# Earlier first-window receiver rows: separate staging for the receiver table, one shared landing buffer, and receiver features for window 0 computed on chip

A Trainium2 kernel in raw Bass, reviewed for correctness before it was run.

## The reference

~~~python
import numpy as np
import jax
import jax.numpy as jnp
def _softmax(x, axis=-1):
    return jax.nn.softmax(x, axis=axis)
def _gelu(x):
    return jax.nn.gelu(x, approximate=True)
def _silu(x):
    return jax.nn.silu(x)
def _sigmoid(x):
    return jax.nn.sigmoid(x)
def _layernorm(x, axis=-1, eps=1e-05):
    m = jnp.mean(x, axis=axis, keepdims=True)
    v = jnp.var(x, axis=axis, keepdims=True)
    return (x - m) / jnp.sqrt(v + eps)
def _scatter_add(tgt, idx, src, axis=0):
    return tgt.at[idx].add(src)
def _segment_sum(src, seg, n):
    return jax.ops.segment_sum(src, seg, n)
kernel_name = 'mk_gnn_resnorm_d1_gnn_r8_60a69c'
def setup_inputs(seed: int=0):
    np.random.seed(seed)
    _w = jnp.asarray
    def _rec_inputs():
        import jax
        import jax.numpy as jnp
        _gk = jax.random.key(seed)
        x = -0.000202 + 1 * jax.random.normal(jax.random.fold_in(_gk, 1), (6250, 128), jnp.float32)
        _s = jax.random.randint(jax.random.fold_in(_gk, 2), (100000,), 0, 6250, jnp.int32)
        _d = jax.random.randint(jax.random.fold_in(_gk, 3), (100000,), 0, 6250, jnp.int32)
        _loop = jnp.arange(6250, dtype=jnp.int32)
        src = jnp.concatenate([_s, _d, _loop])
        dst = jnp.concatenate([_d, _s, _loop])
        _o = jnp.argsort(dst, stable=True)
        src = src[_o]
        dst = dst[_o]
        edge_attr_128 = -8.16379e-05 + 0.999858 * jax.random.normal(jax.random.fold_in(_gk, 12), (206250, 128), jnp.float32)
        return (x, src, dst, edge_attr_128)
    x, src, dst, edge_attr_128 = _rec_inputs()
    def _L0_gnn_setup():
        import jax, jax.numpy as jnp
        import numpy as np
        N_NODES = 6250
        N_EDGES = 100000
        D_FEAT = 128
        N_HEADS = 4
        HEAD_DIM = 32
        def mish(x):
            return x * jnp.tanh(jax.nn.softplus(x))
        key = jax.random.key(seed)
        ks = jax.random.split(key, 12)
        s = 1.0 / np.sqrt(D_FEAT)
        return {'nodes': jax.random.normal(ks[0], (N_NODES, D_FEAT), jnp.float32), 'edges': jax.random.normal(ks[1], (N_EDGES, D_FEAT), jnp.float32), 'Ws_k': jax.random.normal(ks[2], (D_FEAT, N_HEADS, HEAD_DIM), jnp.float32) * s, 'Ws_b': jnp.zeros((N_HEADS, HEAD_DIM), jnp.float32), 'Wr_k': jax.random.normal(ks[3], (D_FEAT, N_HEADS, HEAD_DIM), jnp.float32) * s, 'Wr_b': jnp.zeros((N_HEADS, HEAD_DIM), jnp.float32), 'We_k': jax.random.normal(ks[4], (D_FEAT, N_HEADS, HEAD_DIM), jnp.float32) * s, 'We_b': jnp.zeros((N_HEADS, HEAD_DIM), jnp.float32), 'attn_w': jax.random.normal(ks[5], (HEAD_DIM, 1), jnp.float32) / np.sqrt(HEAD_DIM), 'attn_b': jnp.zeros((1,), jnp.float32), 'senders': jax.random.randint(ks[6], (N_EDGES,), 0, N_NODES, jnp.int32), 'receivers': jax.random.randint(ks[7], (N_EDGES,), 0, N_NODES, jnp.int32)}
    _L0_gnn_all = _L0_gnn_setup()
    _L0_gnn_in = {k: v for k, v in _L0_gnn_all.items() if k in ('Ws_k', 'Ws_b', 'Wr_k', 'Wr_b', 'We_k', 'We_b', 'attn_w', 'attn_b')}
    del _L0_gnn_all
    return {'x': x, 'src': src, 'dst': dst, 'edge_attr_128': edge_attr_128, 'L0_gnn_Ws_k': _L0_gnn_in['Ws_k'], 'L0_gnn_Ws_b': _L0_gnn_in['Ws_b'], 'L0_gnn_Wr_k': _L0_gnn_in['Wr_k'], 'L0_gnn_Wr_b': _L0_gnn_in['Wr_b'], 'L0_gnn_We_k': _L0_gnn_in['We_k'], 'L0_gnn_We_b': _L0_gnn_in['We_b'], 'L0_gnn_attn_w': _L0_gnn_in['attn_w'], 'L0_gnn_attn_b': _L0_gnn_in['attn_b']}
def reference(x, src, dst, edge_attr_128, L0_gnn_Ws_k, L0_gnn_Ws_b, L0_gnn_Wr_k, L0_gnn_Wr_b, L0_gnn_We_k, L0_gnn_We_b, L0_gnn_attn_w, L0_gnn_attn_b):
    import jax
    import jax.numpy as jnp
    def _L0_gnn_ref(nodes, edges, Ws_k, Ws_b, Wr_k, Wr_b, We_k, We_b, attn_w, attn_b, senders, receivers):
        import jax, jax.numpy as jnp
        import numpy as np
        N_NODES = 6250
        N_EDGES = 100000
        D_FEAT = 128
        N_HEADS = 4
        HEAD_DIM = 32
        def mish(x):
            return x * jnp.tanh(jax.nn.softplus(x))
        n = nodes.shape[0]
        sent = jnp.einsum('ef,fhd->ehd', nodes[senders], Ws_k) + Ws_b
        e_att = sent + jnp.einsum('ef,fhd->ehd', edges, We_k) + We_b
        recv = jnp.einsum('ef,fhd->ehd', nodes[receivers], Wr_k) + Wr_b
        logits = jnp.einsum('ehd,do->eho', mish(e_att + recv), attn_w) + attn_b
        seg_max = jax.ops.segment_max(logits, receivers, num_segments=n)
        w = jnp.exp(logits - seg_max[receivers])
        denom = jax.ops.segment_sum(w, receivers, num_segments=n)
        w = w / denom[receivers]
        msg = (w * e_att).reshape(e_att.shape[0], N_HEADS * HEAD_DIM)
        out_nodes = jax.ops.segment_sum(msg, receivers, num_segments=n)
        return out_nodes
    x = _layernorm(x + _L0_gnn_ref(x, edge_attr_128, L0_gnn_Ws_k, L0_gnn_Ws_b, L0_gnn_Wr_k, L0_gnn_Wr_b, L0_gnn_We_k, L0_gnn_We_b, L0_gnn_attn_w, L0_gnn_attn_b, src, dst), axis=-1)
    return x
_drawn_inputs = setup_inputs
def setup_inputs(seed=0):
    import zlib
    import numpy as np
    out = dict(_drawn_inputs(seed))
    spreads = {'L0_gnn_Ws_b': (0.0, 0.1), 'L0_gnn_Wr_b': (0.0, 0.539), 'L0_gnn_We_b': (0.0, 0.1)}
    factors = {}
    for name, (base, spread) in spreads.items():
        noise = np.random.default_rng([zlib.crc32(name.encode()), seed]).standard_normal(out[name].shape)
        drawn = base * np.exp(spread * noise) if base else spread * noise
        out[name] = jnp.asarray(drawn.astype(out[name].dtype))
    for name, factor in factors.items():
        out[name] = (out[name] * factor).astype(out[name].dtype)
    return out
~~~

## The kernel before

This version passed the check below.

Parts that the change does not touch are left out, as marked.

~~~python
from contextlib import ExitStack
import concourse.bass as bass
from concourse import mybir
F32 = mybir.dt.float32
I32 = mybir.dt.int32
BF16 = mybir.dt.bfloat16
ALU = mybir.AluOpType
ACT = mybir.ActivationFunctionType
AX = mybir.AxisListType
P = 128
D = 128
H = 4
HD = D // H
T = 32
CAP = P * T
GT = 4
GROUPS = [(a, GT) for a in range(0, T, GT)]
NG = len(GROUPS)
ZC = D + H
NT = 4
GN = 125
FAR = 2.0 ** 100
TINY = 1e-30
EPS = 1e-5
PREP = 6
AHEAD = 4
SEG_A, SEG_B, SEG_C = 3, 3, 5
ENDS_READ = 2
SEG = SEG_A + SEG_B + SEG_C
FA = 9
FIN_READ = 5
FIN = FA + 1
MSG_NEXT = {4: [0, 1], 5: [2], 6: [3], 7: [4]}
MSG_LAST = {0: [5], 1: [6], 2: [7]}
SUM_NEXT = {5: [0], 6: [1], 7: [2, 3]}
SUM_LAST = {0: [4], 1: [5], 2: [6], 3: [7]}
NCONST = 3
NLATER = 3
VCONST = 12
IOTAS = 11
SEARCH = 3
FLAG = 3
X_LOADS = [(0, 4), (4, 12), (12, 24), (24, 36), (36, 50)]
TABLE_STORES = [(0, 16), (16, 32), (32, 44), (44, 50)]
XR_STORES = [(0, 28), (28, 50)]
ROW_PARTS = [(0, 112), (112, GN)]
LN2 = 0.6931471805599453
ZMAX = 20.0
def gat_kernel(nc, x, src, dst, edges, ws_k, ws_b, wr_k, wr_b, we_k, we_b, attn_w, attn_b, out):
    N = x.shape[0]
    E = edges.shape[0]
    W = -(-E // (CAP - 50))
    S = -(-E // W)
    M = CAP - S
    J = N // GN
    EP = E // GN
    assert N == J * GN and E == GN * EP and W % 2 == 1 and W > 6 and N > 2 * P
    assert X_LOADS[-1][1] == J and TABLE_STORES[-1][1] == J and XR_STORES[-1][1] == J
    BATCHES = [(a, min(GT, J - a)) for a in range(0, J, GT)]
    NB = len(BATCHES)
    ctx = ExitStack()
    with ctx:
        def sb(name, shape, dt=F32):
            return ctx.enter_context(nc.sbuf_tensor(name, shape, dt))
        def sem(name):
            return ctx.enter_context(nc.semaphore(name))
        xs_dram = nc.dram_tensor("xs_table", [N, D], F32).ap()
        xr_dram = nc.dram_tensor("xr_table", [N, D], F32).ap()
        max_dram = nc.dram_tensor("max_table", [N + GN, H], F32).ap()
        acc_dram = nc.dram_tensor("acc_table", [N + GN, ZC], F32).ap()
        z_dram = nc.dram_tensor("z_rows", [E, D], F32).ap()
        logit_dram = nc.dram_tensor("logit_rows", [E, H], F32).ap()
        edge_buf = sb("edge_buf", [P, 2, T, D])
        gath = sb("gath", [P, 2, T, D])
        Z = sb("Z", [P, 2, T * ZC])
        Zv = Z[:, :, :].rearrange("p b (t c) -> p b t c", c=ZC)
        onehot = sb("onehot", [P, 2, T * P])
        OHv = onehot[:, :, :].rearrange("p b (t n) -> p b t n", n=P)
        xT_all = sb("xT_all", [P, J, GN])
        xr_buf = sb("xr_buf", [P, 2, D])
        xr_in = sb("xr_in", [P, 2, D])
        tbuf = sb("tbuf", [P, NT, GT * D])
        edgeT = sb("edgeT", [P, 2, GT, P])
# ... lines 84 to 114 left out
        ident = sb("ident", [P, P])
        ident_half = sb("ident_half", [P, P], BF16)
        iota_i = sb("iota_i", [P, P], I32)
        iota_f = sb("iota_f", [P, P])
        we_sb = sb("we_sb", [P, D])
        ws_sb = sb("ws_sb", [P, D])
        wr_sb = sb("wr_sb", [P, D])
        bias_in = sb("bias_in", [GN, 2, D])
        bias_s = sb("bias_s", [GN, D])
        bias_r = sb("bias_r", [GN, D])
        attn_in = sb("attn_in", [P, HD])
        attn_bias = sb("attn_bias", [P, 1])
        c_one = sb("c_one", [P, 1])
        c_ln2 = sb("c_ln2", [P, 1])
        c_eps = sb("c_eps", [P, 1])
        c_zmax = sb("c_zmax", [P, 1])
        ones = sb("ones", [P, 1])
        x_in = sb("x_in", [P, 2, D])
        den = sb("den", [P, H])
# ... lines 134 to 143 left out
        next_first = sb("next_first", [GN, 1], I32)
        flag_f = sb("flag_f", [1, 1])
        flag_i = sb("flag_i", [1, 1], I32)
        g_small = sb("g_small", [GN, 64])
        g_index = sb("g_index", [GN, 1], I32)
        g_iota = sb("g_iota", [GN, 2], I32)
        g_down_i = sb("g_down_i", [GN, GN], I32)
        flatZ = Z[:, :, :].rearrange("p b f -> p (b f)")
        x_all = flatZ[0:GN, 0:J * D].rearrange("p (j d) -> p j d", d=D)
        xr_stage = x_all
        dst_all = flatZ[0:GN, J * D:J * D + EP].bitcast(I32)
        flatOH = onehot[:, :, :].rearrange("p b f -> p (b f)")
        xs_stage = flatOH[0:GN, 0:J * D].rearrange("p (j d) -> p j d", d=D)
        fall = gath[0:GN, 1, :, :].rearrange("p t d -> p (t d)")[:, 0:EP - 1]
        def ps(name, shape):
            return ctx.enter_context(nc.psum_tensor(name, shape, F32))
        ps_edgeT = ps("ps_edgeT", [P, GT, P])
        ps_onehotT = ps("ps_onehotT", [P, GT, P])
        ps_z = [ps(f"ps_z{i}", [P, GT, D]) for i in range(2)]
        ps_ratio = ps("ps_ratio", [P, GT * D])
        ps_sum = ps("ps_sum", [P, 512])
        ps_dve = ps("ps_dve", [P, 512])
        attn_row = ps_dve[:, 0:D]
# ... lines 167 to 178 left out
        s_dall = sem("s_dall")
        s_pool = sem("s_pool")
        s_vconst = sem("s_vconst")
        s_xT_ps = sem("s_xT_ps")
        s_xT = sem("s_xT")
        s_xs_ps = sem("s_xs_ps")
        s_xs = sem("s_xs")
        s_wr = sem("s_wr")
        s_table = sem("s_table")
        s_xrtable = sem("s_xrtable")
        s_base_in = sem("s_base_in")
        s_base = sem("s_base")
        s_base_ps = sem("s_base_ps")
        base_ready = sem("base_ready")
        s_shift = sem("s_shift")
        moved_ps = sem("moved_ps")
        s_search = sem("s_search")
        s_count = sem("s_count")
        s_row = sem("s_row")
# ... lines 198 to 264 left out
            window(1, 1, 0)
            with eng.Fori(1, W // 2) as i:
                window(i * 2, 0, i)
                window(i * 2 + 1, 1, i)
            window(W - 1, 0, W // 2)
            window(W, 1, W // 2)
            window(W + 1, 0, W // 2 + 1)
        GTILES = E // GN
        g_edge = edge_buf[0:GN, 0, 0, :]
        g_xs = gath[0:GN, 0, 0, :]
        g_xr = gath[0:GN, 0, 1, :]
        g_x = gath[0:GN, 0, 2, :]
        g_acc = gath[0:GN, 0, 3:5, :].rearrange("p t d -> p (t d)")[:, 0:ZC]
        g_new = gath[0:GN, 0, 5:7, :].rearrange("p t d -> p (t d)")[:, 0:ZC]
        g_z = Z[0:GN, 0, 0:D]
        g_msg = Z[0:GN, 0, D:D + ZC]
        g_t = tbuf[0:GN, 0, 0:D]
        g_edgeT = edgeT[:, 0, 0, 0:GN]
        g_same = OHv[0:GN, 0, 0, 0:GN]
        g_bar = OHv[0:GN, 0, 1, 0:GN]
        g_down = OHv[0:GN, 0, 2, 0:GN]
        g_rank = OHv[0:GN, 0, 3, 0:GN]
        g_dst_wide = OHv[0:GN, 0, 4, 0:GN]
# ... lines 288 to 304 left out
        KD = [21, 14, 10]
        KA = [5, 1, 2]
        KP = [3, 2, 0]
# ... lines 308 to 315 left out
        def general_sp(sp):
            past = lambda s, value: wait_apart(sp, s, value, past_sp)
            sp.wait_ge(g_made, 5)
            for w in range(J + 1):
                sp.dma_start(rows(max_dram, w), g_fill[:, 0:H]).then_inc(g_init, 16)
                sp.dma_start(rows(acc_dram, w), g_fill[:, H:H + ZC]).then_inc(g_init, 16)
            sp.wait_ge(g_init, 16 * (2 * J + 2))
            with sp.Fori(0, GTILES) as i:
                sp.dma_start(g_edge, rows(edges, i)).then_inc(g_load[0][0], 16)
                sp.dma_start(g_src, src[bass.ds(i * GN, GN)].unsqueeze(1)).then_inc(g_load[0][1], 16)
                sp.dma_start(g_dst, dst[bass.ds(i * GN, GN)].unsqueeze(1)).then_inc(g_load[0][2], 16)
                past(g_dve[0], i * KD[0] + KD[0])
                sp.dma_start(rows(z_dram, i), g_z).then_inc(g_store[0], 16)
# ... lines 329 to 331 left out
            with sp.Fori(0, GTILES) as i:
                sp.dma_start(g_z, rows(z_dram, i)).then_inc(g_load[1][0], 16)
                sp.dma_start(g_logit, rows(logit_dram, i)).then_inc(g_load[1][1], 16)
                sp.dma_start(g_dst, dst[bass.ds(i * GN, GN)].unsqueeze(1)).then_inc(g_load[1][2], 16)
                past(g_scat[1], i * 16 + 16)
            with sp.Fori(0, J) as i:
                sp.dma_start(g_acc, rows(acc_dram, i)).then_inc(g_load[2][0], 16)
                sp.dma_start(g_x, rows(x, i)).then_inc(g_load[2][1], 16)
                sp.dma_start(g_xr, rows(xr_dram, i)).then_inc(g_load[2][2], 16)
                past(g_dve[2], i * KD[2] + KD[2])
                sp.dma_start(rows(out, i), g_out).then_inc(g_store[2], 16)
                past(g_store[2], i * 16 + 16)
        def general_pool(pool):
            past = lambda s, value: wait_apart(pool, s, value, past_pool)
            at_rows = lambda index: bass.IndirectOffsetOnAxis(ap=index, axis=0)
            nc.gpsimd.iota(g_iota[:, 0:1], pattern=[[0, 1]], base=GN, channel_multiplier=-1).then_inc(g_made, 1)
            nc.gpsimd.iota(g_iota[:, 1:2], pattern=[[0, 1]], base=N, channel_multiplier=1).then_inc(g_made, 1)
            nc.gpsimd.iota(g_down_i[:, :], pattern=[[-1, GN]], base=GN, channel_multiplier=0).then_inc(g_made, 1)
            pool.wait_ge(g_init, 16 * (2 * J + 2))
            with pool.Fori(0, GTILES) as i:
                for landed in g_load[0][1:]:
                    past(landed, i * 16 + 16)
                for k, (to, table, index) in enumerate(((g_xs, xs_dram, g_src), (g_xr, xr_dram, g_dst),
                                                        (g_max, max_dram, g_dst))):
                    nc.gpsimd.indirect_dma_start(to, None, table, at_rows(index)).then_inc(g_gath[0][k], 16)
                past(g_dve[0], i * KD[0] + KD[0])
                nc.gpsimd.indirect_dma_start(max_dram, at_rows(g_index[:, :]), g_newmax, None)\
                    .then_inc(g_scat[0], 16)
            with pool.Fori(0, GTILES) as i:
                past(g_load[1][2], i * 16 + 16)
                for k, (to, table) in enumerate(((g_max, max_dram), (g_acc, acc_dram))):
                    nc.gpsimd.indirect_dma_start(to, None, table, at_rows(g_dst)).then_inc(g_gath[1][k], 16)
                past(g_dve[1], i * KD[1] + KD[1])
                nc.gpsimd.indirect_dma_start(acc_dram, at_rows(g_index[:, :]), g_new, None)\
                    .then_inc(g_scat[1], 16)
        def general_pe(pe):
            unit = ident[0:GN, 0:GN]
            with pe.Fori(0, GTILES) as i:
                pe.wait_ge(g_load[0][0], i * 16 + 16)
                nc.tensor.transpose(p_edge, g_edge, unit).then_inc(g_pe[0], 1)
                pe.wait_ge(g_act[0], i * KA[0] + 1)
                nc.tensor.matmul(p_z, g_edgeT, we_sb[:, :], start=True, stop=True).then_inc(g_pe[0], 1)
# ... lines 374 to 401 left out
        def general_dve(dve):
            V = nc.vector
# ... lines 404 to 425 left out
            V.memset(g_fill[:, 0:H], -FAR).then_inc(g_made, 1)
            V.memset(g_fill[:, H:H + ZC], 0.0).then_inc(g_made, 1)
            dve.wait_ge(g_made, 5)
            V.tensor_copy(g_self, g_iota[:, 0:1]).then_inc(g_made, 1)
# ... lines 430 to 458 left out
            with dve.Fori(0, GTILES) as i:
# ... lines 460 to 470 left out
                dve.wait_ge(g_act[1], i * KA[1] + 1)
                V.tensor_copy(g_msg[:, D:ZC], g_w).then_inc(past_w, 1)
                wait_apart(dve, past_w, i + 1, past_dve)
                step(V.tensor_tensor(heads(g_msg[:, 0:D]), heads(g_z), wide(g_w), ALU.mult))
# ... lines 475 to 495 left out
        def _(sp):
# ... lines 497 to 505 left out
                    sp.wait_ge(gath_landed[b][g], rounds * (16 * n))
                load_senders(b, start)
            def load_receiver_indices(b, start):
                sp.dma_start(dst_i[:, b, :], dst[bass.ds(start, CAP)].rearrange("(p t) -> p t", t=T))\
                    .then_inc(dst_landed[b], 16)
            def first_row(w):
                return sp.value_load(base_i[0:1, bass.ds(w, 1)], min_val=0, max_val=N - P)
            def load_receivers(b, row):
                sp.dma_start(xr_buf[:, b, :], xr_dram[bass.ds(row, P), :]).then_inc(xr_landed[b], 16)
            def load_own(b, row):
                sp.dma_start(xr_in[:, b, :], xr_dram[bass.ds(row, P), :]).then_inc(own_xr_landed[b], 16)
                sp.dma_start(x_in[:, b, :], x[bass.ds(row, P), :]).then_inc(x_landed[b], 16)
            def store(w, b, row):
                wait_apart(sp, fin, w * FIN + FIN, past_sp)
                wait_apart(sp, stored, w * 16 + 17, past_sp)
                sp.dma_start(out[bass.ds(row, P), :], y_out[:, b, :]).then_inc(stored, 16)
            def load(w, b, start):
                wait_apart(sp, edgeT_ps, at(w - 2, NG - 1), past_sp)
                load_edges(b, start)
                wait_apart(sp, z_ready, at(w - 2, NG - 1), past_sp)
                load_receivers(b, first_row(w))
                wait_apart(sp, prep, (w - 1) * PREP, past_sp)
# ... lines 528 to 531 left out
            sp.sem_inc(stored, 17)
            one_row = lambda v: v.rearrange("(o h) d -> o (h d)", o=1).to_broadcast([GN, D])
            sp.dma_start(ws_sb[:, :], ws_k.rearrange("f h d -> f (h d)")).then_inc(s_const, 16)
            for k, bias in enumerate((ws_b, we_b)):
                sp.dma_start(bias_in[:, k, :], one_row(bias)).then_inc(s_const, 16)
            xw = x.rearrange("(p j) d -> p j d", j=J)
            for c, (a, z) in enumerate(X_LOADS):
                for lo, hi in ROW_PARTS:
                    sp.dma_start(x_all[lo:hi, a:z, :], xw[lo:hi, a:z, :]).then_inc(s_xall[c], 16)
            def store_columns(table, stage, a, z, landed):
                tw = table.rearrange("(p j) d -> p j d", j=J)
                for lo, hi in ROW_PARTS:
                    sp.dma_start(tw[lo:hi, a:z, :], stage[lo:hi, a:z, :]).then_inc(landed, 16)
            for a, z in TABLE_STORES:
                sp.wait_ge(s_xs, -(-z // GT))
                store_columns(xs_dram, xs_stage, a, z, s_table)
                if a == 0:
                    load_edges(0, 0)
            by_part = dst.rearrange("(p j) -> p j", j=EP)
            sp.dma_start(dst_all, by_part).then_inc(s_dall, 16)
            sp.dma_start(next_first[0:GN - 1, :], by_part[1:GN, 0:1], allow_slow_non_contiguous=True)\
                .then_inc(s_dall, 16)
            sp.dma_start(next_first[GN - 1:GN, :], by_part[GN - 1:GN, EP - 1:EP], allow_slow_non_contiguous=True)\
                .then_inc(s_dall, 16)
            for a, z in XR_STORES:
                sp.wait_ge(s_xs, NB + -(-z // GT))
                store_columns(xr_dram, xr_stage, a, z, s_xrtable)
            sp.wait_ge(s_xrtable, 16 * 2 * len(XR_STORES))
            sp.wait_ge(s_base, 2)
            load_receivers(0, first_row(0))
            load_edges(1, S - M)
            load_senders(1, S - M)
            load_receiver_indices(1, S - M)
            load_receivers(1, first_row(1))
            load_own(0, first_row(0))
            load_own(1, first_row(1))
            next_senders(0, 1, 2 * S - M)
            load(2, 0, 2 * S - M)
            next_senders(1, 1, 3 * S - M)
            load(3, 1, 3 * S - M)
            next_senders(0, 2, 4 * S - M)
            finish(0, 0)
            with sp.Fori(2, W // 2 - 1) as i:
                load(i * 2, 0, i * (2 * S) - M)
# ... lines 576 to 595 left out
        def _(pool):
            nc.gpsimd.memset(ident[:, :], 0.0).then_inc(s_pool, 1)
            pool.wait_ge(s_pool, 1)
            nc.gpsimd.affine_select(out=ident[:, :], in_=ident[:, :], compare_op=ALU.not_equal, fill=1.0,
                                    base=0, pattern=[[-1, P]], channel_multiplier=1).then_inc(s_pool, 1)
            nc.gpsimd.iota(iota_i[:, :], pattern=[[1, P]], base=0, channel_multiplier=0).then_inc(s_pool, 1)
            nc.gpsimd.iota(iota_pi[:, :], pattern=[[0, 1]], base=0, channel_multiplier=1).then_inc(s_pool, 1)
            def gathers(w, b):
                for g, (a, n) in enumerate(GROUPS):
                    if not isinstance(w, int) or at(w, g) > AHEAD:
                        wait_apart(pool, z_ps, at(w, g) - AHEAD, past_pool)
                    for t in range(a, a + n):
                        nc.gpsimd.indirect_dma_start(
                            gath[:, b, t, :], None, xs_dram,
                            bass.IndirectOffsetOnAxis(ap=src_i[:, b, t:t + 1], axis=0))\
                            .then_inc(gath_landed[b][g], 16)
            pool.wait_ge(s_table, 16 * 2 * len(TABLE_STORES))
            pool.wait_ge(src_landed[0], 16)
            gathers(0, 0)
            pool.wait_ge(s_search, SEARCH)
            pool.wait_ge(src_landed[1], 16)
            gathers(1, 1)
            with pool.Fori(1, W // 2) as i:
                for b in range(2):
                    pool.wait_ge(src_landed[b], i * 16 + 16)
                    gathers(i * 2 + b, b)
            pool.wait_ge(src_landed[0], (W // 2) * 16 + 16)
            gathers(W - 1, 0)
            general(pool, general_pool)
        @block.tensor
        def _(pe):
            def turn_x(i):
                a, n = BATCHES[i]
                for c, (lo, hi) in enumerate(X_LOADS):
                    if a < hi and lo < a + n:
                        pe.wait_ge(s_xall[c], 32)
                wait(pe, s_xT, i - 1)
                for j in range(n):
                    tr = nc.tensor.transpose(xT_ps[i % 2][:, j, 0:GN], x_all[:, a + j, :], ident[0:GN, 0:GN])
# ... lines 635 to 642 left out
            pe.wait_ge(s_pool, 2)
            turn_x(0)
            pe.wait_ge(s_const, 16 * NCONST)
            for i in range(NB):
                if i + 1 < NB:
                    turn_x(i + 1)
                pe.wait_ge(s_xT, i + 1)
                times(i, i, ws_sb)
            pe.wait_ge(s_wr, 32)
            for i in range(NB):
                times(i, NB + i, wr_sb)
            pe.wait_ge(s_later, 16 * NLATER)
            pe.wait_ge(s_base, 2)
            nc.tensor.matmul(ps_ends[:, 0:W + 2], ones_row[:, :], base_row[:, :], start=True, stop=True)\
                .then_inc(s_base_ps, 1)
            def count_unsorted():
                pe.wait_ge(s_search, SEARCH)
                pe.wait_ge(base_ready, 1)
                nc.tensor.matmul(ps_ends[0:1, 64:66], ones[0:GN, 0:1], counts[:, :], start=True, stop=True)\
                    .then_inc(s_count, 1)
            def turn(w, b, k, g):
# ... lines 664 to 674 left out
                                             halves(OHv[:, b, a + j, :]), ident_half[:, :])
                tr.then_inc(onehotT_ps, 1)
            def products(w, b, k, g):
                a, n = GROUPS[g]
                q = g % 2
                pe.wait_ge(edgeT_ready, at(w, g))
                pe.wait_ge(onehotT_ready, at(w, g))
                wait(pe, z_ready, at(w, g) - 2)
                if g == 0:
                    pe.wait_ge(xr_landed[b], k * 16 + 16)
                for j in range(n):
                    nc.tensor.matmul(ps_z[q][:, j, :], edgeT[:, q, j, :], we_sb[:, :], start=True, stop=False)
                    mm = nc.tensor.matmul(ps_z[q][:, j, :], onehotT[:, q, j, :], xr_buf[:, b, :],
                                          start=False, stop=True)
                mm.then_inc(z_ps, 1)
            def sums(w, b, g):
                a, n = GROUPS[g]
                if g == 0:
                    wait(pe, fin, (w - 1) * FIN + FIN_READ)
# ... lines 694 to 710 left out
            def window(w, b, k):
                for g in range(NG):
# ... lines 713 to 725 left out
                    for m in SUM_NEXT.get(g, []) if there(w - 1) else []:
                        sums(w - 1, 1 - b, m)
            pe.wait_ge(s_xs, 2 * NB)
            turn(0, 0, 0, 0)
            turn(0, 0, 0, 1)
# ... lines 731 to 737 left out
        def _(act):
# ... lines 739 to 744 left out
                .then_inc(s_base_in, 16)
            act.dma_start(base_in[:, 0, W - 1:W], dst[(W - 1) * S:(W - 1) * S + 1].unsqueeze(0))\
                .then_inc(s_base_in, 16)
            act.dma_start(base_in[:, 1, 1:W - 1], at_window(S - M - 1, W - 2), allow_slow_non_contiguous=True)\
                .then_inc(s_base_in, 16)
            act.dma_start(base_in[:, 1, W - 1:W], dst[E - CAP - 1:E - CAP].unsqueeze(0)).then_inc(s_base_in, 16)
            for i, (a, n) in enumerate(BATCHES):
                act.wait_ge(s_xT_ps, i + 1)
                nc.scalar.copy(xT_all[:, a:a + n, :], xT_ps[i % 2][:, 0:n, 0:GN]).then_inc(s_xT, 1)
            act.dma_start(wr_sb[:, :], wr_k.rearrange("f h d -> f (h d)")).then_inc(s_wr, 16)
            act.dma_start(bias_r[:, :], one_row(wr_b)).then_inc(s_wr, 16)
            act.dma_start(we_sb[:, :], we_k.rearrange("f h d -> f (h d)")).then_inc(s_later, 16)
            act.dma_start(attn_in[:, :], attn_w.rearrange("d o -> o d").to_broadcast([P, HD])).then_inc(s_later, 16)
            act.wait_ge(s_vconst, 1)
            act.dma_start(attn_bias[:, :], attn_b.rearrange("(a b) -> a b", a=1).to_broadcast([P, 1]))\
                .then_inc(s_later, 16)
            act.wait_ge(s_vconst, VCONST)
            def copy_edgeT(w, b, g):
                n = GROUPS[g][1]
                q = g % 2
                act.wait_ge(edgeT_ps, at(w, g))
                wait(act, z_ps, at(w, g) - 2)
                nc.scalar.copy(edgeT[:, q, 0:n, :], ps_edgeT[:, 0:n, :]).then_inc(edgeT_ready, 1)
            def copy_onehotT(w, b, g):
                n = GROUPS[g][1]
# ... lines 770 to 774 left out
            def bound(w, b, g):
                a, n = GROUPS[g]
                act.wait_ge(z_ready, at(w, g))
                wait(act, logit_ready, at(w, g) - NT)
                tb = tbuf[:, g % NT, 0:n * D].rearrange("p (t d) -> p t d", d=D)
                nc.scalar.activation(tb, Zv[:, b, a:a + n, 0:D], ACT.Relu, bias=c_zmax[:, 0:1], scale=-1.0)\
                    .then_inc(bounded, 1)
            def ratio_step(w, g, k):
                tb = tbuf[:, g % NT, 0:GROUPS[g][1] * D]
                if k == 0:
                    act.wait_ge(bounded, at(w, g))
                    nc.scalar.activation(tb, tb, ACT.Exp, bias=c_zmax[:, 0:1], scale=-1.0).then_inc(exp_done, 1)
                elif k == 1:
                    act.wait_ge(exp_done, at(w, g))
                    nc.scalar.activation(tb, tb, ACT.Square, bias=c_one[:, 0:1]).then_inc(sq_done, 1)
                elif k == 2:
                    act.wait_ge(sq_done, at(w, g))
                    nc.scalar.activation(tb, tb, ACT.Ln, bias=c_one[:, 0:1]).then_inc(ln_done, 1)
                else:
                    act.wait_ge(ln_done, at(w, g))
# ... lines 795 to 808 left out
            def inverse_std(w):
                act.wait_ge(fin, w * FIN + FA)
                nc.scalar.activation(lnv[:, :], mv[:, 1:2], ACT.Ln, bias=c_eps[:, 0:1]).then_inc(rstd_step, 1)
                act.wait_ge(rstd_step, w * 2 + 1)
                nc.scalar.activation(rstd[:, :], lnv[:, :], ACT.Exp, scale=-0.5).then_inc(rstd_step, 1)
# ... lines 814 to 840 left out
        def _(dve):
# ... lines 842 to 851 left out
            nc.vector.tensor_copy(iota_p[:, :], iota_pi[:, :]).then_inc(s_vconst, 1)
            nc.vector.tensor_copy(ident_half[:, :], ident[:, :]).then_inc(s_vconst, 1)
            def row_steps(part):
                if part == 0:
# ... lines 856 to 882 left out
                .then_inc(s_vconst, 1)
            dve.wait_ge(s_vconst, VCONST)
            for done in range(2 * NB):
                a, n = BATCHES[done % NB]
                stage, bias = (xs_stage, bias_s) if done < NB else (xr_stage, bias_r)
                if done == NB:
                    dve.wait_ge(s_wr, 32)
                dve.wait_ge(s_xs_ps, done + 1)
                nc.vector.tensor_tensor(stage[:, a:a + n, :], xs_ps[done % 2][0:GN, 0:n, :],
                                        bias[:, :].unsqueeze(1).to_broadcast([GN, n, D]), ALU.add)\
                    .then_inc(s_xs, 1)
                if done == 0:
                    row_steps(0)
                elif done == 2:
                    row_steps(1)
                elif done == 4:
                    row_steps(2)
            dve.wait_ge(s_later, 16 * NLATER)
            nc.vector.tensor_copy(attn_row.rearrange("p (h d) -> p h d", h=H),
                                  attn_in[:, :].unsqueeze(1).to_broadcast([P, H, HD])).then_inc(prep_row, 1)
            dve.wait_ge(s_base_ps, 1)
            nc.vector.tensor_copy(base_f[:, :], ps_ends[:, 0:W + 2]).then_inc(base_ready, 1)
            dve.wait_ge(base_ready, 1)
            def look_for_unsorted():
                dve.wait_ge(s_dall, 48)
                nc.vector.tensor_tensor(fall, dst_all[:, 1:EP], dst_all[:, 0:EP - 1], ALU.is_lt).then_inc(s_search, 1)
                nc.vector.tensor_tensor(counts[:, 1:2], next_first[:, :], dst_all[:, EP - 1:EP], ALU.is_lt)\
                    .then_inc(s_search, 1)
                dve.wait_ge(s_search, 1)
                nc.vector.tensor_reduce(counts[:, 0:1], fall, AX.X, ALU.add).then_inc(s_search, 1)
            def raise_flag():
                dve.wait_ge(s_count, 1)
                nc.vector.tensor_copy(bad[:, 3 * W:3 * W + 2], ps_ends[0:1, 64:66]).then_inc(s_flag, 1)
                dve.wait_ge(s_flag, 1)
                nc.vector.tensor_reduce(flag_f[:, :], bad[:, :], AX.X, ALU.add).then_inc(s_flag, 1)
                dve.wait_ge(s_flag, 2)
                nc.vector.tensor_copy(flag_i[:, :], flag_f[:, :]).then_inc(s_flag, 1)
            def last_rows():
                delta, start = base_f[:, W:W + 1], base_f[:, W + 1:W + 2]
                nc.vector.tensor_scalar(iota_d[:, :], iota_f[:, :], iota_p[:, 0:1], None, ALU.subtract)\
                    .then_inc(s_shift, 1)
                nc.vector.tensor_scalar(early[:, :], iota_f[:, :], start, None, ALU.is_lt).then_inc(s_shift, 1)
                nc.vector.tensor_scalar(own[:, :], iota_p[:, :], start, None, ALU.is_ge).then_inc(s_shift, 1)
                dve.wait_ge(s_shift, 2)
                nc.vector.scalar_tensor_tensor(out=shift[:, :], in0=iota_d[:, :], scalar=delta, in1=early[:, :],
                                               op0=ALU.is_equal, op1=ALU.mult).then_inc(s_shift, 1)
            def prepare(w, b, k, part):
                base = w * PREP
                if part == 1:
                    dve.wait_ge(dst_landed[b], k * 16 + 16)
                    nc.vector.tensor_scalar(local[:, b, :], dst_i[:, b, :], base_f[:, bass.ds(w, 1)], None,
                                            ALU.subtract).then_inc(prep, 1)
                    nc.vector.tensor_scalar(far[:, b, :], dst_i[:, b, :], FAR, None, ALU.mult).then_inc(prep, 1)
                elif part == 2:
                    dve.wait_ge(prep, base + 2)
                    f = far[:, b, :].unsqueeze(1)
                    nc.vector.tensor_tensor(pen[:, b, 0:H * T].rearrange("p (h t) -> p h t", t=T)[:, :, 1:T],
                                            f[:, :, 0:T - 1].to_broadcast([P, H, T - 1]),
                                            f[:, :, 1:T].to_broadcast([P, H, T - 1]), ALU.subtract).then_inc(prep, 1)
                    nc.vector.tensor_scalar(pen_head[:, b, :], far[:, b, :], far[:, b, 0:1], -1.0, ALU.subtract,
                                            ALU.mult).then_inc(prep, 1)
                    nc.vector.tensor_scalar(pen_tail[:, b, :], far[:, b, :], far[:, b, T - 1:T], None,
                                            ALU.subtract).then_inc(prep, 1)
                    nc.vector.tensor_copy(far_ends[:, b, :, :],
                                          far[:, b, 0:T:T - 1].unsqueeze(2).to_broadcast([P, 2, H])).then_inc(prep, 1)
            def one_hots(w, b, g):
                a, n = GROUPS[g]
                wait(dve, sum_ready, at(w - 2, g))
                dve.wait_ge(prep, w * PREP + 1)
                nc.vector.tensor_tensor(OHv[:, b, a:a + n, :],
                                        iota_f[:, :].unsqueeze(1).to_broadcast([P, n, P]),
                                        local[:, b, a:a + n].unsqueeze(2).to_broadcast([P, n, P]),
                                        ALU.is_equal).then_inc(onehot_ready, 1)
            def add_gathered(w, b, k, g):
                a, n = GROUPS[g]
                dve.wait_ge(z_ps, at(w, g))
                if g == 0 and not there(w - 1):
                    dve.wait_ge(s_xrtable, 16 * 2 * len(XR_STORES))
                dve.wait_ge(gath_landed[b][g], k * (16 * n) + 16 * n)
                nc.vector.tensor_tensor(Zv[:, b, a:a + n, 0:D], ps_z[g % 2][:, 0:n, :],
                                        gath[:, b, a:a + n, :], ALU.add).then_inc(z_ready, 1)
            def mish(w, b, g):
                a, n = GROUPS[g]
                dve.wait_ge(ratio_ready, at(w, g))
                tb = tbuf[:, g % NT, 0:n * D].rearrange("p (t d) -> p t d", d=D)
                ratio = ps_ratio[:, 0:n * D].rearrange("p (t d) -> p t d", d=D)
                nc.vector.scalar_tensor_tensor(out=tb, in0=ratio, scalar=1.0, in1=Zv[:, b, a:a + n, 0:D],
                                               op0=ALU.subtract, op1=ALU.mult, reverse0=True)\
                    .then_inc(mish_ready, 1)
            def score(w, b, g):
# ... lines 973 to 975 left out
                row = attn_row.unsqueeze(1)
                nc.vector.tensor_tensor(tb, tb, row.to_broadcast([P, n, D]), ALU.mult).then_inc(scored, 1)
            def reduce_heads(w, b, g):
                a, n = GROUPS[g]
# ... lines 980 to 983 left out
            def maxima_in_partitions(w, b):
# ... lines 985 to 988 left out
                dve.wait_ge(logit_ready, at(w, NG - 1))
                nc.vector.tensor_scalar(lg, lg, attn_bias[:, 0:1], None, ALU.add).then_inc(seg, 1)
                dve.wait_ge(seg, base + 1)
                nc.vector.tensor_tensor_scan(run_, pen[:, b, 0:H * T], lg, 0.0, ALU.add, ALU.max).then_inc(seg, 1)
                dve.wait_ge(seg, base + 2)
                nc.vector.tensor_tensor_scan(row_[:, ::-1], pen[:, b, 1:H * T + 1][:, ::-1], run_[:, ::-1], 0.0,
                                             ALU.add, ALU.max).then_inc(seg, 1)
            def maxima_over_partitions(w):
                base = w * SEG + SEG_A
# ... lines 998 to 1006 left out
                nc.vector.tensor_tensor_scan(item_max[:, ::-1], item_pen[:, 1:2 * P + 1][:, ::-1],
                                             item_run[:, ::-1], 0.0, ALU.add, ALU.max).then_inc(seg, 1)
            def subtract_maxima(w, b, part):
                base = w * SEG + SEG_A + SEG_B
                if part == 0:
                    dve.wait_ge(back_ps, w + 1)
                    for k, pens in enumerate((pen_head, pen_tail)):
                        nc.vector.tensor_tensor(ends_max[:, k, :, :],
                                                pens[:, b, :].unsqueeze(1).to_broadcast([P, H, T]),
                                                ps_ends[:, k * H:(k + 1) * H].unsqueeze(2).to_broadcast([P, H, T]),
                                                ALU.add).then_inc(seg, 1)
                elif part == 1:
                    dve.wait_ge(seg, base + 2)
# ... lines 1020 to 1029 left out
            def weights_near(w, b):
                dve.wait_ge(w_ready, w + 1)
                nc.vector.tensor_copy(weight, Zv[:, b, :, D:ZC]).then_inc(w_near, 1)
            def messages(w, b, g):
                a, n = GROUPS[g]
# ... lines 1035 to 1038 left out
            def attended(w, b, k, part):
# ... lines 1040 to 1042 left out
                if part == 0:
                    dve.wait_ge(sum_ready, at(w, NG - 1))
                    nc.vector.tensor_scalar(den[:, :], ps_sum[:, D:ZC], TINY, None, ALU.max).then_inc(fin, 1)
                    nc.vector.tensor_scalar(has[:, :], ps_sum[:, D:ZC], 0.0, None, ALU.is_gt).then_inc(fin, 1)
                elif part == 1:
                    dve.wait_ge(fin, base + 2)
                    nc.vector.reciprocal(rden[:, :], den[:, :]).then_inc(fin, 1)
                    dve.wait_ge(own_xr_landed[b], k * 16 + 16)
                    nc.vector.tensor_tensor(heads(rcv[:, :]), heads(xr_in[:, b, :]), wide(has[:, :]), ALU.mult)\
                        .then_inc(fin, 1)
# ... lines 1053 to 1141 left out
_INS = ["x", "src", "dst", "edge_attr_128", "L0_gnn_Ws_k", "L0_gnn_Ws_b", "L0_gnn_Wr_k", "L0_gnn_Wr_b",
        "L0_gnn_We_k", "L0_gnn_We_b", "L0_gnn_attn_w", "L0_gnn_attn_b"]
def kernel(**inputs):
# ... lines 1145 to 1150 left out
    for name in _INS:
        a = _np.ascontiguousarray(inputs[name])
        arrays[f"in_{name}_dram"] = a
        args.append(nc.dram_tensor(f"in_{name}_dram", a.shape, _mybir.dt.from_np(a.dtype), kind="ExternalInput").ap())
    shape = tuple(inputs["x"].shape)
    args.append(nc.dram_tensor("out_0_dram", shape, _mybir.dt.float32, kind="ExternalOutput").ap())
# ... lines 1157 to 1160 left out
~~~

## The change

The change takes the round trip through the receiver table out of the start of the first window. The receiver stage moves out of `Z` into the half of a new shared `landing` buffer that the first window does not use, so window 0 can write `Z` without waiting for the table stores. The first 128 rows of `x` are loaded directly, transposed on the tensor engine, multiplied by `wr_sb` and biased into `xr_buf[:, 0, :]`, which replaces the first receiver load. Waits for the table stores move to where the late halves of `landing` are reused.

~~~diff
--- before.py
+++ after.py
@@ -54,8 +54,9 @@
     M = CAP - S
     J = N // GN
     EP = E // GN
     assert N == J * GN and E == GN * EP and W % 2 == 1 and W > 6 and N > 2 * P
+    assert J * D + EP - 1 <= 2 * T * D
     assert X_LOADS[-1][1] == J and TABLE_STORES[-1][1] == J and XR_STORES[-1][1] == J
     BATCHES = [(a, min(GT, J - a)) for a in range(0, J, GT)]
     NB = len(BATCHES)
     ctx = ExitStack()
@@ -69,10 +70,11 @@
         max_dram = nc.dram_tensor("max_table", [N + GN, H], F32).ap()
         acc_dram = nc.dram_tensor("acc_table", [N + GN, ZC], F32).ap()
         z_dram = nc.dram_tensor("z_rows", [E, D], F32).ap()
         logit_dram = nc.dram_tensor("logit_rows", [E, H], F32).ap()
-        edge_buf = sb("edge_buf", [P, 2, T, D])
-        gath = sb("gath", [P, 2, T, D])
+        landing = sb("landing", [P, 4, T, D])
+        edge_buf = landing[:, 0:2, :, :]
+        gath = [landing[:, 3, :, :], landing[:, 2, :, :]]
         Z = sb("Z", [P, 2, T * ZC])
         Zv = Z[:, :, :].rearrange("p b (t c) -> p b t c", c=ZC)
         onehot = sb("onehot", [P, 2, T * P])
         OHv = onehot[:, :, :].rearrange("p b (t n) -> p b t n", n=P)
@@ -120,9 +122,10 @@
         ws_sb = sb("ws_sb", [P, D])
         wr_sb = sb("wr_sb", [P, D])
         bias_in = sb("bias_in", [GN, 2, D])
         bias_s = sb("bias_s", [GN, D])
-        bias_r = sb("bias_r", [GN, D])
+        bias_r = sb("bias_r", [P, D])
+        x_firstT = sb("x_firstT", [P, P])
         attn_in = sb("attn_in", [P, HD])
         attn_bias = sb("attn_bias", [P, 1])
         c_one = sb("c_one", [P, 1])
         c_ln2 = sb("c_ln2", [P, 1])
@@ -149,13 +152,14 @@
         g_iota = sb("g_iota", [GN, 2], I32)
         g_down_i = sb("g_down_i", [GN, GN], I32)
         flatZ = Z[:, :, :].rearrange("p b f -> p (b f)")
         x_all = flatZ[0:GN, 0:J * D].rearrange("p (j d) -> p j d", d=D)
-        xr_stage = x_all
+        flat_late = landing[:, 1:3, :, :].rearrange("p b t d -> p (b t d)")
+        xr_stage = flat_late[0:GN, 0:J * D].rearrange("p (j d) -> p j d", d=D)
         dst_all = flatZ[0:GN, J * D:J * D + EP].bitcast(I32)
         flatOH = onehot[:, :, :].rearrange("p b f -> p (b f)")
         xs_stage = flatOH[0:GN, 0:J * D].rearrange("p (j d) -> p j d", d=D)
-        fall = gath[0:GN, 1, :, :].rearrange("p t d -> p (t d)")[:, 0:EP - 1]
+        fall = flat_late[0:GN, 2 * T * D - (EP - 1):2 * T * D]
         def ps(name, shape):
             return ctx.enter_context(nc.psum_tensor(name, shape, F32))
         ps_edgeT = ps("ps_edgeT", [P, GT, P])
         ps_onehotT = ps("ps_onehotT", [P, GT, P])
@@ -184,8 +188,11 @@
         s_xs_ps = sem("s_xs_ps")
         s_xs = sem("s_xs")
         s_wr = sem("s_wr")
         s_table = sem("s_table")
+        s_first_ps = sem("s_first_ps")
+        s_first_T = sem("s_first_T")
+        s_first_xr = sem("s_first_xr")
         s_xrtable = sem("s_xrtable")
         s_base_in = sem("s_base_in")
         s_base = sem("s_base")
         s_base_ps = sem("s_base_ps")
@@ -270,13 +277,13 @@
             window(W, 1, W // 2)
             window(W + 1, 0, W // 2 + 1)
         GTILES = E // GN
         g_edge = edge_buf[0:GN, 0, 0, :]
-        g_xs = gath[0:GN, 0, 0, :]
-        g_xr = gath[0:GN, 0, 1, :]
-        g_x = gath[0:GN, 0, 2, :]
-        g_acc = gath[0:GN, 0, 3:5, :].rearrange("p t d -> p (t d)")[:, 0:ZC]
-        g_new = gath[0:GN, 0, 5:7, :].rearrange("p t d -> p (t d)")[:, 0:ZC]
+        g_xs = gath[0][0:GN, 0, :]
+        g_xr = gath[0][0:GN, 1, :]
+        g_x = gath[0][0:GN, 2, :]
+        g_acc = gath[0][0:GN, 3:5, :].rearrange("p t d -> p (t d)")[:, 0:ZC]
+        g_new = gath[0][0:GN, 5:7, :].rearrange("p t d -> p (t d)")[:, 0:ZC]
         g_z = Z[0:GN, 0, 0:D]
         g_msg = Z[0:GN, 0, D:D + ZC]
         g_t = tbuf[0:GN, 0, 0:D]
         g_edgeT = edgeT[:, 0, 0, 0:GN]
@@ -511,10 +518,12 @@
             def first_row(w):
                 return sp.value_load(base_i[0:1, bass.ds(w, 1)], min_val=0, max_val=N - P)
             def load_receivers(b, row):
                 sp.dma_start(xr_buf[:, b, :], xr_dram[bass.ds(row, P), :]).then_inc(xr_landed[b], 16)
+            def load_own_receivers(b, row):
+                sp.dma_start(xr_in[:, b, :], xr_dram[bass.ds(row, P), :]).then_inc(own_xr_landed[b], 16)
             def load_own(b, row):
-                sp.dma_start(xr_in[:, b, :], xr_dram[bass.ds(row, P), :]).then_inc(own_xr_landed[b], 16)
+                load_own_receivers(b, row)
                 sp.dma_start(x_in[:, b, :], x[bass.ds(row, P), :]).then_inc(x_landed[b], 16)
             def store(w, b, row):
                 wait_apart(sp, fin, w * FIN + FIN, past_sp)
                 wait_apart(sp, stored, w * 16 + 17, past_sp)
@@ -537,8 +546,9 @@
             xw = x.rearrange("(p j) d -> p j d", j=J)
             for c, (a, z) in enumerate(X_LOADS):
                 for lo, hi in ROW_PARTS:
                     sp.dma_start(x_all[lo:hi, a:z, :], xw[lo:hi, a:z, :]).then_inc(s_xall[c], 16)
+            sp.dma_start(x_in[:, 0, :], x[0:P, :]).then_inc(x_landed[0], 16)
             def store_columns(table, stage, a, z, landed):
                 tw = table.rearrange("(p j) d -> p j d", j=J)
                 for lo, hi in ROW_PARTS:
                     sp.dma_start(tw[lo:hi, a:z, :], stage[lo:hi, a:z, :]).then_inc(landed, 16)
@@ -557,14 +567,13 @@
                 sp.wait_ge(s_xs, NB + -(-z // GT))
                 store_columns(xr_dram, xr_stage, a, z, s_xrtable)
             sp.wait_ge(s_xrtable, 16 * 2 * len(XR_STORES))
             sp.wait_ge(s_base, 2)
-            load_receivers(0, first_row(0))
             load_edges(1, S - M)
             load_senders(1, S - M)
             load_receiver_indices(1, S - M)
             load_receivers(1, first_row(1))
-            load_own(0, first_row(0))
+            load_own_receivers(0, first_row(0))
             load_own(1, first_row(1))
             next_senders(0, 1, 2 * S - M)
             load(2, 0, 2 * S - M)
             next_senders(1, 1, 3 * S - M)
@@ -605,15 +614,16 @@
                     if not isinstance(w, int) or at(w, g) > AHEAD:
                         wait_apart(pool, z_ps, at(w, g) - AHEAD, past_pool)
                     for t in range(a, a + n):
                         nc.gpsimd.indirect_dma_start(
-                            gath[:, b, t, :], None, xs_dram,
+                            gath[b][:, t, :], None, xs_dram,
                             bass.IndirectOffsetOnAxis(ap=src_i[:, b, t:t + 1], axis=0))\
                             .then_inc(gath_landed[b][g], 16)
             pool.wait_ge(s_table, 16 * 2 * len(TABLE_STORES))
             pool.wait_ge(src_landed[0], 16)
             gathers(0, 0)
             pool.wait_ge(s_search, SEARCH)
+            pool.wait_ge(s_xrtable, 16 * 2 * len(XR_STORES))
             pool.wait_ge(src_landed[1], 16)
             gathers(1, 1)
             with pool.Fori(1, W // 2) as i:
                 for b in range(2):
@@ -648,10 +658,16 @@
                     turn_x(i + 1)
                 pe.wait_ge(s_xT, i + 1)
                 times(i, i, ws_sb)
             pe.wait_ge(s_wr, 32)
+            pe.wait_ge(x_landed[0], 16)
+            pe.wait_ge(s_xT, NB)
+            nc.tensor.transpose(xT_ps[NB % 2][:, 0, :], x_in[:, 0, :], ident[:, :]).then_inc(s_first_ps, 1)
             for i in range(NB):
                 times(i, NB + i, wr_sb)
+            pe.wait_ge(s_first_T, 1)
+            nc.tensor.matmul(ps_sum[:, 0:D], x_firstT[:, :], wr_sb[:, :], start=True, stop=True)\
+                .then_inc(s_first_ps, 1)
             pe.wait_ge(s_later, 16 * NLATER)
             pe.wait_ge(s_base, 2)
             nc.tensor.matmul(ps_ends[:, 0:W + 2], ones_row[:, :], base_row[:, :], start=True, stop=True)\
                 .then_inc(s_base_ps, 1)
@@ -680,9 +696,12 @@
                 pe.wait_ge(edgeT_ready, at(w, g))
                 pe.wait_ge(onehotT_ready, at(w, g))
                 wait(pe, z_ready, at(w, g) - 2)
                 if g == 0:
-                    pe.wait_ge(xr_landed[b], k * 16 + 16)
+                    if not there(w - 1):
+                        pe.wait_ge(s_first_xr, 1)
+                    else:
+                        pe.wait_ge(xr_landed[b], k * 16 + (16 if b else 0))
                 for j in range(n):
                     nc.tensor.matmul(ps_z[q][:, j, :], edgeT[:, q, j, :], we_sb[:, :], start=True, stop=False)
                     mm = nc.tensor.matmul(ps_z[q][:, j, :], onehotT[:, q, j, :], xr_buf[:, b, :],
                                           start=False, stop=True)
@@ -750,10 +769,12 @@
             act.dma_start(base_in[:, 1, W - 1:W], dst[E - CAP - 1:E - CAP].unsqueeze(0)).then_inc(s_base_in, 16)
             for i, (a, n) in enumerate(BATCHES):
                 act.wait_ge(s_xT_ps, i + 1)
                 nc.scalar.copy(xT_all[:, a:a + n, :], xT_ps[i % 2][:, 0:n, 0:GN]).then_inc(s_xT, 1)
+            act.wait_ge(s_first_ps, 1)
+            nc.scalar.copy(x_firstT[:, :], xT_ps[NB % 2][:, 0, :]).then_inc(s_first_T, 1)
             act.dma_start(wr_sb[:, :], wr_k.rearrange("f h d -> f (h d)")).then_inc(s_wr, 16)
-            act.dma_start(bias_r[:, :], one_row(wr_b)).then_inc(s_wr, 16)
+            act.dma_start(bias_r[:, :], wr_b.rearrange("(o h) d -> o (h d)", o=1).to_broadcast([P, D])).then_inc(s_wr, 16)
             act.dma_start(we_sb[:, :], we_k.rearrange("f h d -> f (h d)")).then_inc(s_later, 16)
             act.dma_start(attn_in[:, :], attn_w.rearrange("d o -> o d").to_broadcast([P, HD])).then_inc(s_later, 16)
             act.wait_ge(s_vconst, 1)
             act.dma_start(attn_bias[:, :], attn_b.rearrange("(a b) -> a b", a=1).to_broadcast([P, 1]))\
@@ -888,16 +909,18 @@
                 if done == NB:
                     dve.wait_ge(s_wr, 32)
                 dve.wait_ge(s_xs_ps, done + 1)
                 nc.vector.tensor_tensor(stage[:, a:a + n, :], xs_ps[done % 2][0:GN, 0:n, :],
-                                        bias[:, :].unsqueeze(1).to_broadcast([GN, n, D]), ALU.add)\
+                                        bias[0:GN, :].unsqueeze(1).to_broadcast([GN, n, D]), ALU.add)\
                     .then_inc(s_xs, 1)
                 if done == 0:
                     row_steps(0)
                 elif done == 2:
                     row_steps(1)
                 elif done == 4:
                     row_steps(2)
+            dve.wait_ge(s_first_ps, 2)
+            nc.vector.tensor_tensor(xr_buf[:, 0, :], ps_sum[:, 0:D], bias_r[:, :], ALU.add).then_inc(s_first_xr, 1)
             dve.wait_ge(s_later, 16 * NLATER)
             nc.vector.tensor_copy(attn_row.rearrange("p (h d) -> p h d", h=H),
                                   attn_in[:, :].unsqueeze(1).to_broadcast([P, H, HD])).then_inc(prep_row, 1)
             dve.wait_ge(s_base_ps, 1)
@@ -955,13 +978,11 @@
                                         ALU.is_equal).then_inc(onehot_ready, 1)
             def add_gathered(w, b, k, g):
                 a, n = GROUPS[g]
                 dve.wait_ge(z_ps, at(w, g))
-                if g == 0 and not there(w - 1):
-                    dve.wait_ge(s_xrtable, 16 * 2 * len(XR_STORES))
                 dve.wait_ge(gath_landed[b][g], k * (16 * n) + 16 * n)
                 nc.vector.tensor_tensor(Zv[:, b, a:a + n, 0:D], ps_z[g % 2][:, 0:n, :],
-                                        gath[:, b, a:a + n, :], ALU.add).then_inc(z_ready, 1)
+                                        gath[b][:, a:a + n, :], ALU.add).then_inc(z_ready, 1)
             def mish(w, b, g):
                 a, n = GROUPS[g]
                 dve.wait_ge(ratio_ready, at(w, g))
                 tb = tbuf[:, g % NT, 0:n * D].rearrange("p (t d) -> p t d", d=D)
~~~

## The check

The check is the build for the chip, then a run in the instruction-level simulator with its race detector on. The run must end, and the outputs must be finite and agree with the reference within bounds. The ways it can end:

A. it passes
B. a data race: two accesses to the same memory (SBUF, PSUM or DRAM) that nothing orders, a PSUM bank conflict among them
C. a semaphore race: a wait that different increments can meet, or an increment or clear that is not ordered with a wait and can change what the wait sees
D. deadlock or hang: instructions wait on each other for ever, whether the build finds the cycle, the simulator stops, or the run times out
E. NaN or inf turns up in an output or on the way
F. wrong values: finite, but they differ from the reference by more than the check allows
G. a read of memory that was never written or still holds another tile's data, or an access out of bounds
H. the build refuses the kernel: no space, an operand or instruction that the hardware rules do not allow, or a check of the builder such as low-precision accumulation
I. the chip stops the program with an error

## The review, before the run

Numbers used: N=6250, E=206250, W=51, S=4045, M=51, J=50, EP=1650, NB=13.

**Startup order between PE and ACT (least trusted).** The new PE sequence is `pe.wait_ge(s_wr, 32)`, then `pe.wait_ge(x_landed[0], 16)`, `pe.wait_ge(s_xT, NB)`, and only then the transpose with `.then_inc(s_first_ps, 1)`.
- `s_wr` gets its 32 from two DMAs on the ACT queue, `wr_sb` and `bias_r`, 16 each. The same threshold of 32 on DVE agrees that there are no other contributions.
- On ACT the new lines `act.wait_ge(s_first_ps, 1)` and the copy into `x_firstT` stand before both of those `dma_start` calls. ACT runs its stream in order, so it does not issue them until `s_first_ps` reaches 1.
- The first increment of `s_first_ps` is the transpose. The second is the `ps_sum` matmul, which comes later on PE.
- So PE needs `s_wr` = 32 before it raises `s_first_ps`, and ACT needs `s_first_ps` = 1 before it starts the DMAs that raise `s_wr`. Both counts stay at 0.

Before the change, ACT went straight from the 13 `xT_all` copies to the two DMAs, so the PE wait was harmless. No other increment shown breaks the cycle.

State at the stall:
- PE has finished 13 `times(i, i, ws_sb)`.
- DVE has done 13 `s_xs` increments and stops at `if done == NB: dve.wait_ge(s_wr, 32)`.
- SP stores the sender table, issues the `dst_all` loads, then stops at `s_xs >= NB + 7` for the first `XR_STORES` entry.
- Pool can finish `gathers(0, 0)` and stops at `s_search >= 3`, because DVE has not reached the search.

No engine can move. This is not a rare interleaving: it happens on every run.

**Shared landing buffer.** `flat_late` is `landing[:, 1:3]`, 8192 floats: `edge_buf` half 1, then `gath[1]`. `xr_stage` takes 0..6400 and `fall` takes 6543..8192, so they are disjoint, as the new assert says (8049 <= 8192). `load_edges(1, ...)` follows SP's `s_xrtable` wait. `gathers(1, 1)` follows Pool's waits on `s_search` and `s_xrtable`. `edge_buf[0]` and `gath[0]` lie outside `flat_late`. Safe.

**Z.** `x_all` is now read only by PE transposes, which precede `z_ps`. Dropping the `s_xrtable` wait in `add_gathered` is therefore sound. `dst_all` lies in `Z` half 1 (6400..8050), and the first gather into `gath[1]` waits for the search. Safe.

**Transpose target.** NB % 2 = 1, and `xT_ps[1]` was last used by batch 11. `s_xT >= 13` means ACT has copied it out. Shapes are [128,128] throughout. Safe.

**xr_buf and xr_landed.** Window 0 waits `s_first_xr`. Window 2 (b=0, k=1) now waits for 16, which is the first load into that half. Half 1 keeps `k*16+16`. The reload by `load(2, 0, ...)` waits for `z_ready` of window 0. Safe.

**x_landed and x_in.** Half 0 still receives one increment of 16 for window 0, only earlier. The rows are right if window 0 starts at row 0, as it does here. Safe.

**ps_sum.** DVE reads it at `s_first_ps >= 2`; later sums are behind `s_first_xr`. The bank behind `ps_ends` is not shown. If it were `ps_sum`'s bank, the `base_row` matmul could collide with that read, but execution does not get there.

**Build.** SBUF grows by 512 bytes per partition and three semaphores are added. The visible `gath` uses all follow the new list form; a leftover tuple index in a part not shown would stop the build.

**Numerics.** The first-window receiver rows use the same fp32 product and bias. No concern.

Chances: A 2, B 2, C 1, D 91, E 0.5, F 1, G 0.5, H 2, I 0.

Forecast: D

## The result

The version deadlocked.

~~~text
DeadlockException: Deadlock detected!
simulate(): machine quiescent with 6 timeline(s) still parked — deadlock:
  core 0 I-1769: parked on SemWait { wait: SyncWait { sync_type: semaphore, id: 114, ant_name: Some("s_wr"), wait_mode: sem_ge_imm, wait_value: Some(32), wait_reg: None }, receive_overhead_ns: 12 }
  core 0 I-3198: parked on SemWait { wait: SyncWait { sync_type: semaphore, id: 116, ant_name: Some("s_first_ps"), wait_mode: sem_ge_imm, wait_value: Some(1), wait_reg: None }, receive_overhead_ns: 8 }
  core 0 I-3199: parked on DeviceAcquire { device: Engine { engine: Activation, component: WAIT_STAGE }, role: OTHER, parts: DeviceParts { mask: 65535, mode: 0 } }
  core 0 I-4202: parked on SemWait { wait: SyncWait { sync_type: semaphore, id: 114, ant_name: Some("s_wr"), wait_mode: sem_ge_imm, wait_value: Some(32), wait_reg: None }, receive_overhead_ns: 11 }
  core 0 I-84: parked on SemWait { wait: SyncWait { sync_type: semaphore, id: 113, ant_name: Some("s_xs"), wait_mode: sem_ge_imm, wait_value: Some(20), wait_reg: None }, receive_overhead_ns: 0 }
  core 0 I-980: parked on SemWait { wait: SyncWait { sync_type: semaphore, id: 197, ant_name: Some("z_ps"), wait_mode: sem_ge_imm, wait_value: Some(1), wait_reg: None }, receive_overhead_ns: 8 }
  Core 0: PE waits for ACT, ACT waits for PE.
  The program has branches, so an instruction said to be still to come may never run.
  Core 0: PE is stuck at I-1769 (EventSemaphore, just before kernel.py:664): s_wr (Sem114) is 0 and must be >= 32. ACT I-3199 (DMACopy, kernel.py:775) would add 16, but comes 1 instruction after I-3198, where ACT is stuck; 1 more instruction would add to it.
  Core 0: ACT is stuck at I-3198 (TensorCopy, kernel.py:774): s_first_ps (Sem116) is 0 and must be >= 1. PE I-1770 (Matmult, kernel.py:664) would add 1, but comes 1 instruction after I-1769, where PE is stuck; 1 more instruction would add to it.
  Core 0: PL is stuck at I-980 (EventSemaphore, just before kernel.py:617): z_ps (Sem197) is 0 and must be >= 1. PE I-1871 (Matmult, kernel.py:706) would add 1, but comes 81 instructions after I-1769, where PE is stuck; 39 more instructions would add to it.
  Core 0: SP is stuck at I-84 (DMACopy, kernel.py:554): s_xs (Sem113) is 13 and must be >= 20. DVE I-4203 (TensorTensor, kernel.py:912) would add 1, but comes 1 instruction after I-4202, where DVE is stuck; 12 more instructions would add to it.
[cut]
~~~

## The repair

A later version passed the same check. Against the failing version:

~~~diff
--- before.py
+++ after.py
@@ -652,22 +652,22 @@
                 mm.then_inc(s_xs_ps, 1)
             pe.wait_ge(s_pool, 2)
             turn_x(0)
             pe.wait_ge(s_const, 16 * NCONST)
             for i in range(NB):
                 if i + 1 < NB:
                     turn_x(i + 1)
                 pe.wait_ge(s_xT, i + 1)
                 times(i, i, ws_sb)
-            pe.wait_ge(s_wr, 32)
             pe.wait_ge(x_landed[0], 16)
             pe.wait_ge(s_xT, NB)
             nc.tensor.transpose(xT_ps[NB % 2][:, 0, :], x_in[:, 0, :], ident[:, :]).then_inc(s_first_ps, 1)
+            pe.wait_ge(s_wr, 32)
             for i in range(NB):
                 times(i, NB + i, wr_sb)
             pe.wait_ge(s_first_T, 1)
             nc.tensor.matmul(ps_sum[:, 0:D], x_firstT[:, :], wr_sb[:, :], start=True, stop=True)\
                 .then_inc(s_first_ps, 1)
             pe.wait_ge(s_later, 16 * NLATER)
             pe.wait_ge(s_base, 2)
             nc.tensor.matmul(ps_ends[:, 0:W + 2], ones_row[:, :], base_row[:, :], start=True, stop=True)\
                 .then_inc(s_base_ps, 1)
~~~

## Which parts matter

Each of these was run through the same check:

- only the part of the repair at lines 661 to 661 (from `pe.wait_ge(s_wr, 32)`) of the failing version: read memory that it had not written, or went out of bounds ("RuntimeError: Attempt to read data for sbuf tensor wr_sb (id: 51) accessed memory that's uninitialized")
- only the part of the repair at lines 665 to 665 (from `for i in range(NB):`) of the failing version: deadlocked, as before

## Why

**Code order on PE.** After the loop of `times(i, i, ws_sb)`, PE has `pe.wait_ge(s_wr, 32)`, then `pe.wait_ge(x_landed[0], 16)` and `pe.wait_ge(s_xT, NB)`. Next comes the transpose of `x_in[:, 0, :]` with `.then_inc(s_first_ps, 1)`. The wait on `s_wr` therefore stands before the first increment of `s_first_ps`. The second increment, on the `ps_sum` matmul, comes later still.

**Code order on ACT.** After the 13 `xT_all` copies, ACT has `act.wait_ge(s_first_ps, 1)` and the copy into `x_firstT`. Only then come the two `act.dma_start` lines for `wr_sb` and `bias_r`, each with `.then_inc(s_wr, 16)`. Together they are the whole 32, and both stand after the wait on `s_first_ps`.

**Who waits for whom.** PE waits for `s_wr` to reach 32, and ACT holds those two DMAs. ACT waits for `s_first_ps` to reach 1, and PE holds that transpose. Each engine runs its own stream in order, so both semaphores stay at 0.

The tool reports exactly this: "PE waits for ACT, ACT waits for PE." PE is at I-1769 with `s_wr` 0 of 32, and I-1770, one instruction later, would add to `s_first_ps`. ACT is at I-3198 with `s_first_ps` 0 of 1, and I-3199, the next instruction, would add 16 to `s_wr`.

**The other engines are victims.**
- DVE has completed NB = 13 stage additions and stops at `if done == NB:` `dve.wait_ge(s_wr, 32)`.
- SP needs `NB + -(-z // GT)` = 13 + 7 = 20 for the first entry of `XR_STORES`. The tool shows `s_xs` at 13.
- Pool stops inside its gathers at `z_ps` 1, because `at(w, g) > AHEAD` throttles them on PE progress that never comes.

The previous version had the same PE wait and passed. There, ACT reached the two DMAs with no wait on PE beyond the `xT_all` copies. The fault is the new ACT wait ahead of old DMAs, combined with a new PE producer placed behind an old PE wait.

**The repair.** It moves one line, `pe.wait_ge(s_wr, 32)`, from before the transpose to just before the loop of `times(i, NB + i, wr_sb)`. The transpose reads `x_in` and `ident` and never needs `wr_sb`. PE can now raise `s_first_ps`, ACT copies and issues both DMAs, and PE then waits for them before the first use of `wr_sb`. This cures the cycle and keeps the ordering.

The two halves were run apart, and both are needed.
- With only the early wait removed, the run stopped on an uninitialised read of `wr_sb`. No PE wait shown then holds the first receiver matmuls back until the weights land.
- With only the later wait added, the early one remained and the kernel deadlocked as before.

No other line changed between the failing and the passing version. The `landing` layout, `xr_stage`, `fall`, the new receiver waits and the moved `s_xrtable` waits have nothing to do with this failure.

Issuing the two ACT DMAs before `act.wait_ge(s_first_ps, 1)` should also break the cycle (not run).

**Not settled.** The message for the first half-run names `wr_sb` but not the matmul that read it. By code order, the first of the second `times` loop is the likely reader.

## On a chip

Yes, it should hang on a chip: the two waits can never be met, whatever the timing, provided that the chip, like the simulator, holds ACT's DMAs behind the copy that waits on `s_first_ps`. This rests on the code and on the Trainium skill's page "Debugging Trainium Hangs", which lists unsatisfiable semaphore waits among the causes of a kernel hang; no chip run is shown.

## The review in hindsight

The review was right, and for the right reason. The deciding step was to list what stands before each producer: "On ACT the new lines `act.wait_ge(s_first_ps, 1)` and the copy into `x_firstT` stand before both of those `dma_start` calls", set against the PE wait that precedes the transpose. Checking that 32 is made of only those two DMAs closed the case. The stall states given for DVE (13 increments) and SP (`NB + 7`) match the tool.

There is one real flaw, which does not touch the verdict. The review says "Pool can finish `gathers(0, 0)` and stops at `s_search >= 3`". The tool shows Pool parked on `z_ps` at 1, inside the gathers. The review assumed the first window's gathers run freely. The visible condition `at(w, g) > AHEAD`, with `AHEAD = 4` and eight groups per window, already holds the later groups back until PE produces `z_ps`.

The review's findings on the `landing` layout, `Z`, `xr_buf` and `x_landed` agree with the passing later version, which keeps those lines unchanged.

## What to carry to other kernels

When a wait is added to an engine that also issues DMAs, list every DMA after it in that stream and ask whether the awaited engine needs one of them first. When a producer is inserted into a stream, check each wait ahead of it, including old ones that were harmless before. Check that each wait stands before the first instruction that needs it and not ahead of a producer that its own setter awaits: placed too early it can close a cycle, and simply deleted it can expose unwritten memory, as the two partial runs show.
